# A change to a kernel

A Trainium2 kernel in raw Bass. Each change is traced through the code before it is run; then its result is given, and at the end why.

## The inputs

The reference program's inputs, by name, type and shape:

~~~text
x: float32 [32, 128, 128]
ctx_768: float32 [32, 77, 96]
g_xattn: float32 [1]
g_ffn: float32 [1]
L0_xattn_norm_g: float32 [128]
L0_xattn_norm_b: float32 [128]
L0_xattn_tnorm_g: float32 [96]
L0_xattn_tnorm_b: float32 [96]
L0_xattn_Wq: float32 [128, 128]
L0_xattn_bq: float32 [128]
L0_xattn_Wk: float32 [96, 128]
L0_xattn_bk: float32 [128]
L0_xattn_Wv: float32 [96, 128]
L0_xattn_bv: float32 [128]
L0_ffn_w_router: float32 [128, 8]
L0_ffn_w1: float32 [8, 128, 128]
L0_ffn_w2: float32 [8, 128, 128]
~~~

## The kernel

This version passes the check below. Parts that the changes do not touch are left out, as marked.

~~~python
from contextlib import ExitStack
import concourse.bass as bass
from concourse import mybir
ALU = mybir.AluOpType
ACT = mybir.ActivationFunctionType
AX = mybir.AxisListType
F32 = mybir.dt.float32
F32R = mybir.dt.float32r
U32 = mybir.dt.uint32
G = 4
CH = 4
SPLITS = 2
SLOTS = 4
EPS = 1e-5
def landed(s, par, dmas=1):
# ... lines 16 to 46 left out
def flamingo_kernel(nc, x, ctx, g_xattn, g_ffn, norm_g, norm_b, tnorm_g, tnorm_b,
                    Wq, bq, Wk, bk, Wv, bv, w_router, w1, w2, out):
    B, T, D = x.shape
    N, L = ctx.shape[1:]
    E = w_router.shape[1]
    H = 16
    HD = D // H
    S = B // G
    GT = G * T
    NP = N + 1
    J = CH
    QROWS = J * HD
    QR = 3 * QROWS
    Q_DMAS = 3
    MR = QR + SPLITS * J
    NC = H // CH
    VC = 2 * HD
    VT = 2 * VC
# ... lines 65 to 72 left out
    with ExitStack() as stack:
        def sb(name, shape, dt=F32):
            return stack.enter_context(nc.sbuf_tensor(name, shape, dt))
        def sem(name):
            return stack.enter_context(nc.semaphore(name))
        def sems(name, n):
            return [sem(f"{name}{i}") for i in range(n)]
        ident = sb("ident", [128, 128])
        ones = sb("ones", [SPLITS, G * NP])
        neg_half = sb("neg_half", [128, G])
        bq_rows = sb("bq_rows", [QR, NC])
        wq_rows = sb("wq_rows", [D, NC, QR])
# ... lines 85 to 90 left out
        wr = sb("wr", [D, E])
        w1_in = sb("w1_in", [D, E, D])
        w1_hi = sb("w1_hi", [D, E, D], F32R)
        w1_lo = sb("w1_lo", [D, E, D], F32R)
        w2s = sb("w2s", [D, E, D])
# ... lines 96 to 102 stand in the diff
        x_sb = sb("x_sb", [T, XB, G, D])
        ctx_sb = sb("ctx_sb", [N, 2, G, L])
        x_st = sb("x_st", [T, G, 6])
        c_st = sb("c_st", [N, G, 6])
        x_mv = sb("x_mv", [T, G, 2])
        c_mv = sb("c_mv", [N, G, 2])
        nrm = sb("nrm", [T, 4, G])
        xn = sb("xn", [T, G, D])
        cn = sb("cn", [N, G, L])
        xnT = sb("xnT", [D, GT])
        cnT = sb("cnT", [L + 1, G * N])
        q_hi = sb("q_hi", [D, GT], F32R)
        q_lo = sb("q_lo", [D, GT], F32R)
# ... lines 116 to 122 stand in the diff
        mT = sb("mT", [SPLITS * H, 2, T], F32R)
        LR = NC + 1
        p32 = sb("p32", [N, LR, CH * T])
# ... lines 126 to 152 left out
        bank_h = [ps("h_0"), ps("h_1")]
        bank_y = ps("y")
        bank_c = ps("c")
# ... lines 156 to 162 stand in the diff
        x_in, ctx_in = sems("x_in", 2), sems("ctx_in", 2)
        x_first, ctx_first = sems("x_first", 2), sems("ctx_first", 2)
        ab_ready, ab_taken = sems("ab_ready", 6), sems("ab_taken", 6)
        stats_d, norm_d, norm_p = sem("stats_d"), sem("norm_d"), sem("norm_p")
        zeroed, padded = sems("zeroed", 2), sem("padded")
        q_stacked, k_stacked, k_lo_stacked = sems("q_stacked", 2), sems("k_stacked", 2), sems("k_lo_stacked", 2)
        ones_made, ones_in, v_ones = sem("ones_made"), sems("ones_in", 2), sems("v_ones", 2)
        max_d = sem("max_d")
        m_in = sems("m_in", G)
        s2_ready = sem("s2_ready")
        p_done, pv_done, o_taken, o_turned = sem("p_done"), sem("pv_done"), sem("o_taken"), sem("o_turned")
        post_d, post_p, late_d = sem("post_d"), sem("post_p"), sem("late_d")
        low_d, low_p = sem("low_d"), sem("low_p")
        gate_d, gate_e, gate_p = sem("gate_d"), sem("gate_e"), sem("gate_p")
        g_stored = sems("g_stored", 2)
        g_in = [sems(f"g_in{par}_", len(GATE_CUTS) - 1) for par in range(2)]
        xT_done, hi_k, hi_q, v_done = sem("xT_done"), sem("hi_k"), sem("hi_q"), sem("v_done")
        h_ready, u_done, hs_done, y_done = sem("h_ready"), sem("u_done"), sem("hs_done"), sem("y_done")
        y_added = sem("y_added")
        relu_done, y_weighed, den_inverted = sem("relu_done"), sem("y_weighed"), sem("den_inverted")
# ... lines 183 to 188 stand in the diff
        block = stack.enter_context(nc.Block())
        def apart(eng):
            eng.sem_inc(held_apart, 1)
        ab_turns = ab_sequence(S)
        def ab(s, name):
            if (name, s) in SIDE:
                return SIDE[name, s]
            k = ab_turns[name, s]
            return k % 2, k // 2 + 1
# ... lines 198 to 203 left out
        def slots(i, par):
# ... lines 205 to 207 left out
            for j in range(SLOTS):
# ... lines 209 to 211 left out
                sf, d, (sp, ep), experts = ffn_units(i, j)
                held = (sp, sp % 2, ep) if exists(sp) else None
                ffn = (sf, par ^ d, held, experts if exists(sf) else (None,) * 3)
# ... lines 215 to 217 left out
        def exists(t):
            return 0 <= t < S
        def mark_values(eng, engine, par):
            eng.wait_ge(v_ones[par], ONES[par] - 2)
            for odd in range(2):
                k = VC * odd + HD
                engine.memset(vs[:, par].rearrange("n b (m o) k -> n o (b m) k", o=2)[:, odd, :, k:k + 1],
                              1.0).then_inc(v_ones[par], 1)
        def k_shared(s):
            return {0: 0, 1: J - 1}.get(s, J)
        def k_hi_landed(s, par):
            return 16 * sum(2 * J - k_shared(t) for t in range(par, s + 1, 2))
# ... lines 230 to 236 stand in the diff
        def spread(t):
            return exists(t) and not last(t)
        weigh_banks = [bank_c, bank_s2[0], bank_s2[1], bank_y]
        @block.sync
        def _(sp):
            def stack_k(s, par):
                if s >= 2:
                    sp.wait_ge(s2_ready, NC * G * (s - 1))
                    apart(sp)
                if s < 2:
                    sp.wait_ge(zeroed[par], ZEROED[par])
                sp.wait_ge(hi_k, s + 1)
                for term in (0, 2):
                    for i in range(J):
# ... lines 251 to 258 stand in the diff
                    sp.wait_ge(hi_q, s)
                else:
                    bank, n = ab(s, "q")
# ... lines 262 to 268 stand in the diff
                        .then_inc(q_stacked[par], 16)
            def max_rows(s, par, j):
                bank, n = ab(s, f"mT{j}")
                sp.wait_ge(ab_taken[bank], n)
                sp.dma_start(qs[QR:MR, par, :, T * j:T * j + T].bitcast(F32),
                             mT[:, j % 2, :].bitcast(F32)).then_inc(m_in[j], 16)
            def spread_gates(s, par):
                sp.wait_ge(gates_copied, s + 1)
                sp.dma_start(gates_dram[par].rearrange("e b t -> (e b) t"), gatesT[:, :]).then_inc(g_stored[par], 16)
            def broadcast_gates(s, par, part):
                if part == 0:
                    sp.wait_ge(g_stored[par], landed(s, par))
                e0, e1 = GATE_CUTS[part], GATE_CUTS[part + 1]
                src = gates_dram[par, e0:e1].rearrange("e b t -> (e b t)").rearrange("(o n) -> o n", o=1)
                sp.dma_start(gb[:, par, e0:e1].rearrange("p e n -> p (e n)"),
                             src.broadcast_to([D, (e1 - e0) * GT])).then_inc(g_in[par][part], 16)
            sp.dma_start(ctx_sb[:, 0], ctx_v[0]).then_inc(ctx_first[0], 16)
            for dst, src in ((wk_in[:, :], Wk), (col(TG, L), tnorm_g.rearrange("(n o) -> n o", o=1)),
                             (col(TB, L), tnorm_b.rearrange("(n o) -> n o", o=1))):
                with nc.allow_non_contiguous_dma(reason="short vectors"):
                    sp.dma_start(dst, src).then_inc(ctx_w, 16)
            for i in range(J):
                with nc.allow_non_contiguous_dma(reason="short vectors"):
                    sp.dma_start(vec[QROWS * i:QROWS * i + QROWS, BK:BK + 1],
                                 bk[QROWS * i:QROWS * i + QROWS].rearrange("(g d o) -> d g o", d=HD,
                                                                           o=1)).then_inc(bk_in, 16)
            for i in range(J // 2, J):
                with nc.allow_non_contiguous_dma(reason="short vectors"):
                    sp.dma_start(vec[QROWS * i:QROWS * i + QROWS, BQ:BQ + 1],
                                 bq[QROWS * i:QROWS * i + QROWS].rearrange("(g d o) -> d g o", d=HD,
                                                                           o=1)).then_inc(bq_in, 16)
            sp.dma_start(ctx_sb[:, 1], ctx_v[1]).then_inc(ctx_first[1], 16)
            sp.dma_start(x_sb[:, 1], x_v[1]).then_inc(x_first[1], 16)
            for dst, src in ((wv[0:L, :], Wv), (wv[L:L + 1, :], bv.rearrange("(o n) -> o n", o=1))):
                sp.dma_start(dst, src).then_inc(v_w, 16)
            def unit_rows(par):
                sp.wait_ge(zeroed[par], ZEROED[par])
# ... lines 306 to 313 stand in the diff
                    if near[2]:
                        max_rows(*near[2])
# ... lines 316 to 322 left out
                    if made:
                        stack_k(*made)
                        if made[0] >= 2:
                            stack_q(*made, 0)
# ... lines 327 to 338 stand in the diff
            for half in range(2):
                b = 2 * half
                sp.wait_ge(last_weighed, half + 1)
                sp.dma_start(out_v[S - 1][:, b:b + 2], y_out[:, (S - 1) % 2, b:b + 2]).then_inc(last_stored, 16)
            for par in range(2):
                sp.wait_ge(stored[par], 16 * (S // 2 - (par == (S - 1) % 2)))
            sp.wait_ge(last_stored, 16 * 2)
        @block.tensor
        def _(pe):
            def claim(s, name, free=False):
                bank, n = ab(s, name)
                if n > 1 and not free:
                    pe.wait_ge(ab_taken[bank], n - 1)
                return bank_ab[bank], ab_ready[bank]
            def transpose_ctx(s):
                pe.wait_ge(norm_d, at(NORM, s, "ctx_normed"))
                p, ready = claim(s, "ctxT")
                for b in range(G):
                    mm = nc.tensor.transpose(p[0:L, N * b:N * b + N], cn[:, b, :], ident[0:N, 0:N])
                mm.then_inc(ready, 1)
            def transpose_x(s):
                pe.wait_ge(norm_d, at(NORM, s, "x_normed"))
                p, ready = claim(s, "xT")
                for b in range(G):
                    mm = nc.tensor.transpose(p[:, T * b:T * b + T], xn[:, b, :], ident[:, :])
                mm.then_inc(ready, 1)
            def project_keys(s):
                bank, n = ab(s, "ctxT")
                pe.wait_ge(ab_taken[bank], n)
                if s == 0:
                    pe.wait_ge(w_made, 1)
                p, ready = claim(s, "k")
                nc.tensor.matmul(p[:, 0:G * N], wk[:, :], cnT[0:L, :], start=True, stop=True).then_inc(ready, 1)
            def project_queries(s):
                bank, n = ab(s, "xT")
                pe.wait_ge(ab_taken[bank], n)
                if s == 1:
                    pe.wait_ge(w_made, 6)
                p, ready = claim(s, "q")
                nc.tensor.matmul(p[:, :], wq[:, :], xnT[:, :], start=True, stop=True).then_inc(ready, 1)
# ... lines 379 to 383 left out
            def project_query_rows(s):
                bank, n = ab(s, "xT")
                pe.wait_ge(ab_taken[bank], n)
                pe.wait_ge(w_made, 5)
                for term in range(3):
                    for c in range(NC):
                        r = QROWS * term
                        mm = nc.tensor.matmul(bank_s2[0][r:r + QROWS, c:c + 1],
                                              ident[:, :].rearrange("p (m g) -> p g m", g=NC)[:, c, :], col(BQS),
                                              start=True, stop=True)
                mm.then_inc(bias_turned, 1)
                for c in range(NC):
                    nc.tensor.matmul(q_banks[c][0:QR, :], wq_rows[:, c, :], xnT[:, :],
                                     start=True, stop=True).then_inc(q_rows, 1)
            def project_values(s):
# ... lines 399 to 401 left out
                p, ready = claim(s, "v")
                for b in range(G):
                    mm = nc.tensor.matmul(p[0:N, D * b:D * b + D], cnT[:, N * b:N * b + N], wv[:, :],
                                          start=True, stop=True)
                mm.then_inc(ready, 1)
# ... lines 407 to 412 stand in the diff
                if j == 0 and c == 0:
                    stacked(s, par)
# ... lines 415 to 422 stand in the diff
                nc.tensor.transpose(p[0:SPLITS * H, 0:T],
                                    m_parts[:, :, :, :].rearrange("t i a c -> t (i a c)").bitcast(F32),
                                    ident[:, :]).then_inc(ready, 1)
            def scoresT(s, par, j, c):
                if s < 2 and (j, c) == (0, 0):
                    pe.wait_ge(ones_in[par], 16 * J)
                if c == 0:
                    pe.wait_ge(m_in[j], 16 * s + 16)
                m = NC * (G * s + j) + c
                if m >= 2:
# ... lines 433 to 439 stand in the diff
                n = G * s + j
                m = NC * n + c
                if c == 0:
                    if j == 0:
                        bank, k = ab(s, "v")
                        pe.wait_ge(v_done, s + 1)
                        pe.wait_ge(ab_taken[bank], k)
                    if s < 2 and j == 0:
                        pe.wait_ge(v_ones[par], ONES[par])
                    if n == 0:
                        pe.wait_ge(q_rows_made, NC)
                    if n > 0:
                        pe.wait_ge(post_d, at(POST, n - 1, "scaled"))
                if c == NC - 1 or n == G * S - 1:
                    pe.wait_ge(p_done, m + 1)
                r = T * (c // 2)
                for i in range(J):
                    mm = nc.tensor.matmul(bank_c[VT * i:VT * i + VT, r:r + T], vs[:, par, j, NC * i + c, :],
                                          p32[:, m % LR, T * i:T * i + T], start=(c == 0), stop=(c % 2 == 1),
                                          skip_group_check=True)
                mm.then_inc(pv_done, 1)
            def turn_heads(s, par, j):
                n = G * s + j
                pe.wait_ge(o_taken, n + 1)
                for r in range(2, 4):
                    mm = nc.tensor.transpose(bank_c[:, T * r:T * r + T], oT[:, T * r - 2 * T:T * r - T], ident[:, :])
                mm.then_inc(o_turned, 1)
            def turn(s, par, j):
                pe.wait_ge(post_d, at(POST, G * s + j, "normed"))
                p, ready = claim(s, f"turn{j}", j in (0, 3) and not last(s) and (s, j) != (0, 0))
# ... lines 470 to 476 stand in the diff
                nc.tensor.matmul(p[:, 0:E], xT32[:, j % 2, :], wr[:, :], start=True, stop=True).then_inc(ready, 1)
            def gates_turn(s):
# ... lines 479 to 495 left out
            def output(s, par, e):
                pe.wait_ge(hs_done, E * s + e + 1)
                for b in range(G):
                    mm = nc.tensor.matmul(bank_y[:, D * b:D * b + D], hs[:, e % 2, T * b:T * b + T], w2s[:, e, :],
                                          start=(e == 0 and b == 0), stop=(e == E - 1), skip_group_check=True)
                mm.then_inc(y_done, 1)
            def output_alone(s, par, e):
# ... lines 503 to 505 left out
                if e in (1, 2):
                    pe.wait_ge(p_done, NC * G * (s + 1))
# ... lines 508 to 512 left out
                for b in range(G):
                    mm = nc.tensor.matmul(p[:, D * b:D * b + D], hs[:, e % 2, T * b:T * b + T], w2s[:, e, :],
                                          start=True, stop=True)
                mm.then_inc(y_done, 1)
            pe.wait_ge(const_made, CONSTS)
            keep_on(bank_s2[1], 7)
            def closing(j, near, ffn):
                sf, pf, held, e = ffn
# ... lines 521 to 539 left out
            def step(i, par):
                for j, near, nxt, third, turned, made, ffn in slots(i, par):
                    sf, pf, held, e = ffn
# ... lines 543 to 633 left out
        def _(act):
            def evacuate_xT(s):
# ... lines 636 to 639 left out
                nc.scalar.activation(xnT[:, :], bank_ab[bank][:, :], ACT.Identity, bias=col(NB_),
                                     scale=col(NG)).then_inc(ab_taken[bank], 1)
            def evacuate_ctxT(s):
# ... lines 643 to 646 left out
                nc.scalar.activation(cnT[0:L, :], bank_ab[bank][0:L, 0:G * N], ACT.Identity, bias=col(TB, L),
                                     scale=col(TG, L)).then_inc(ab_taken[bank], 1)
            def max_store(s, par, j):
                bank, k = ab(s, f"mT{j}")
                act.wait_ge(ab_ready[bank], k)
                nc.scalar.activation(mT[:, j % 2, :], bank_ab[bank][0:SPLITS * H, 0:T],
                                     ACT.Copy).then_inc(ab_taken[bank], 1)
# ... lines 654 to 656 left out
            def evacuate_k(s, par):
                bank, n = ab(s, "k")
# ... lines 659 to 662 left out
                else:
                    act.wait_ge(bk_in, 16 * J)
                    act.wait_ge(padded, 1)
                nc.scalar.activation(k_hi[:, :, 0:N], bank_ab[bank][:, 0:G * N].rearrange("p (b n) -> p b n", n=N),
                                     ACT.Identity, bias=col(BK)).then_inc(hi_k, 1)
            def stack_first_k():
                act.wait_ge(zeroed[0], ZEROED[0])
# ... lines 670 to 677 stand in the diff
                act.wait_ge(ab_ready[bank], n)
                if s > 1:
                    act.wait_ge(q_stacked[1 - par], q_landed(s - 1, 1 - par))
                nc.scalar.activation(q_hi[:, :], bank_ab[bank][:, :], ACT.Identity,
                                     bias=col(BQS)).then_inc(hi_q, 1)
            def split_query_rows(s, par):
                act.wait_ge(bias_turned, 1)
                nc.scalar.activation(bq_rows[:, :], bank_s2[0][0:QR, 0:NC], ACT.Copy).then_inc(bias_in, 1)
                act.wait_ge(bias_in, 1)
                for c in range(NC):
                    act.wait_ge(q_rows, c + 1)
                    nc.scalar.activation(qs[0:QR, par, c, :], q_banks[c][0:QR, :], ACT.Identity,
                                         bias=bq_rows[:, c:c + 1]).then_inc(q_rows_hi, 1)
            def evacuate_v(s, par):
                bank, n = ab(s, "v")
                if s >= 2:
                    act.wait_ge(pv_done, NC * G * (s - 1))
# ... lines 695 to 697 left out
                for odd, done in enumerate((v_done, ab_taken[bank])):
                    k = VC * odd
                    nc.scalar.activation(vs[:, par].rearrange("n b (m o) k -> n o (b m) k", o=2)[:, odd, :, k:k + HD],
                                         bank_ab[bank][0:N, :].rearrange("n (m o d) -> n o m d", o=2, d=HD)[:, odd],
                                         ACT.Copy, scale=col(GX, N)).then_inc(done, 1)
            def evacuate_heads(s, par, j):
                act.wait_ge(pv_done, NC * (G * s + j) + NC)
                nc.scalar.activation(oT[:, :], bank_c[:, 0:2 * T], ACT.Copy).then_inc(o_taken, 1)
            def evacuate_turned(s, par, j):
                bank, n = ab(s, f"turn{j}")
                act.wait_ge(ab_ready[bank], n)
                nc.scalar.activation(xT32[:, j % 2, :], bank_ab[bank][:, 0:T], ACT.Copy).then_inc(xT_done, 1)
                nc.scalar.activation(x_hi[:, par, T * j:T * j + T], bank_ab[bank][:, 0:T],
                                     ACT.Copy).then_inc(ab_taken[bank], 1)
            def stack_q_rows(s, par):
# ... lines 713 to 720 stand in the diff
                                     ident[0:N, :].rearrange("n (o k) -> n o k", o=1)
                                     .broadcast_to([N, (some.stop - some.start) * H * VT // D, D]),
                                     ACT.Copy, scale=0.0).then_inc(v_ones[par], 1)
            def exponent(s, par, j, c):
                m = NC * (G * s + j) + c
                act.wait_ge(s2_ready, m + 1)
                src = bank_s2[c % 2][0:N, :]
# ... lines 728 to 739 left out
            def load_experts(dst, src, loaded):
                act.dma_start(dst, src).then_inc(loaded, 16)
            def prepare_experts(part):
                e = E // 2 * (part % 2)
                if part < 2:
                    act.wait_ge(first_in, 16)
# ... lines 746 to 752 stand in the diff
            def gate_exp(s):
                act.wait_ge(gate_d, at(GATE, s, "diff"))
                nc.scalar.activation(gt[:, 1, :], gt[:, 0, :], ACT.Exp).then_inc(gate_e, 1)
                nc.scalar.activation(gt[:, 2, :], gt[:, 0, :], ACT.Exp, scale=0.5).then_inc(gate_e, 1)
            act.dma_start(x_sb[:, 0], x_v[0]).then_inc(x_first[0], 16)
            for dst, src in ((col(GX), g_xattn.rearrange("(n o) -> n o", o=1).broadcast_to([128, 1])),
                             (col(GF), g_ffn.rearrange("(n o) -> n o", o=1).broadcast_to([128, 1]))):
# ... lines 760 to 765 left out
            for i in range(J // 2):
                with nc.allow_non_contiguous_dma(reason="short vectors"):
                    act.dma_start(vec[QROWS * i:QROWS * i + QROWS, BQ:BQ + 1],
                                  bq[QROWS * i:QROWS * i + QROWS].rearrange("(g d o) -> d g o", d=HD,
# ... lines 770 to 776 stand in the diff
                                     ACT.Copy, scale=0.0).then_inc(zeroed[1], 1)
            act.wait_ge(gains_in, 16 * 2)
            nc.scalar.activation(vec[:, GX:GX + 2], vec[:, GX:GX + 2], ACT.Tanh).then_inc(tanh_done, 1)
            act.wait_ge(tanh_done, 1)
            def step(i, par):
# ... lines 782 to 793 stand in the diff
                        evacuate_k(1, 1)
                        max_store(*near[2])
# ... lines 796 to 806 left out
                    if i >= S:
                        if near[-1]:
                            evacuate_heads(*near[-1])
                        for one in e[1:]:
                            if one is not None:
# ... lines 812 to 839 left out
                    if e[1] is not None and j != 2:
                        squared(sf, e[1])
# ... lines 842 to 850 left out
                        gate_rows(i - 1)
                    if e[1] is not None and j == 2:
# ... lines 853 to 859 stand in the diff
                    if turned:
                        evacuate_xT(turned[0])
# ... lines 862 to 869 left out
        def _(dve):
# ... lines 871 to 918 left out
            def low_keys(s, par):
                bank, n = ab(s, "k")
# ... lines 921 to 923 left out
                nc.vector.scalar_tensor_tensor(out=k_lo[:, :, 0:N],
                                               in0=bank_ab[bank][:, 0:G * N].rearrange("p (b n) -> p b n", n=N),
                                               scalar=col(BK), in1=k_hi[:, :, 0:N].bitcast(F32), op0=ALU.add,
                                               op1=ALU.subtract).then_inc(ab_taken[bank], 1)
                yield
# ... lines 929 to 934 stand in the diff
                yield
            def low_query_rows(s, par):
                r = 2 * QROWS
                for c in range(NC):
                    dve.wait_ge(q_rows_hi, c + 1)
                    nc.vector.scalar_tensor_tensor(out=qs[r:QR, par, c, :], in0=q_banks[c][r:QR, :],
                                                   scalar=bq_rows[r:QR, c:c + 1], in1=qs[r:QR, par, c, :].bitcast(F32),
                                                   op0=ALU.add, op1=ALU.subtract).then_inc(q_rows_made, 1)
                    yield
            def maximum(s, par, j):
                n = G * s + j
                for c, u in enumerate("abcd"):
                    bank, k = ab(s, f"s1{u}{j}")
                    dve.wait_ge(ab_ready[bank], k)
                    nc.vector.tensor_reduce(negm[:, :, c],
                                            bank_ab[bank][:, 0:J * NP].rearrange("t (i n) -> t i n", n=NP)[:, :, 0:N],
                                            AX.X, ALU.max, negate=True).then_inc(ab_taken[bank], 1)
                    yield
                for bank, k in {b: k for b, k in (ab(s, f"s1{u}{j}") for u in "abcd")}.items():
                    dve.wait_ge(ab_taken[bank], k)
# ... lines 955 to 960 left out
            def attended(s, par, j):
# ... lines 962 to 964 left out
                nc.vector.reciprocal(rden[:, :].rearrange("t (h o) -> t h o", o=1),
                                     view[:, :, HD:HD + 1]).then_inc(post_d, 1)
# ... lines 967 to 975 left out
                nc.vector.tensor_tensor(x1[:, s % 3, j, :].rearrange("t (i r e) -> t i r e", i=J, r=2),
                                        x_sb[:, s % XB, j, :].rearrange("t (i r e) -> t i r e", i=J, r=2),
                                        o[:, :].rearrange("t (r i e) -> t i r e", i=J, r=2), ALU.add).then_inc(post_d, 1)
# ... lines 979 to 991 left out
            def low_x(s, par, j):
                bank, k = ab(s, f"turn{j}")
                dve.wait_ge(ab_taken[bank], k)
                nc.vector.tensor_tensor(x_lo[:, par, T * j:T * j + T], xT32[:, j % 2, :],
                                        x_hi[:, par, T * j:T * j + T].bitcast(F32), ALU.subtract).then_inc(low_d, 1)
            def routed(s, par, j):
# ... lines 998 to 1002 left out
                nc.vector.tensor_copy(logits[:, j, :], bank_ab[bank][:, 0:E]).then_inc(ab_taken[bank], 1)
            def gate(s):
                bank, k = ab(s, "route3")
                dve.wait_ge(ab_taken[bank], k)
# ... lines 1007 to 1047 left out
            def gated(s, par, e):
                n = E * s + e
                if e in GATE_CUTS:
                    dve.wait_ge(g_in[par][GATE_CUTS.index(e)], landed(s, par))
                dve.wait_ge(h_ready, n + 1)
                nc.vector.scalar_tensor_tensor(out=u[:, e % 2, :], in0=bank_h[e % 2][:, :], scalar=0.0,
                                               in1=gb[:, par, e, :], op0=ALU.max, op1=ALU.mult).then_inc(u_done, 1)
# ... lines 1055 to 1089 left out
            nc.vector.memset(ones[:, :], 1.0).then_inc(ones_made, 1)
            nc.vector.memset(cnT[L:L + 1, :], 1.0).then_inc(ones_made, 1)
            nc.vector.memset(ks[:, 0, 2:4].bitcast(F32), 0.0).then_inc(zeroed[0], 1)
            nc.vector.memset(k_hi[:, :, N:NP].bitcast(F32), 0.0).then_inc(padded, 1)
            nc.vector.memset(k_lo[:, :, N:NP].bitcast(F32), 0.0).then_inc(padded, 1)
# ... lines 1095 to 1097 left out
            nc.vector.tensor_copy(wk[:, :].rearrange("c (i d g) -> c i d g", i=J, d=HD),
                                  wk_in[:, :].rearrange("c (i g d) -> c i d g", i=J, d=HD)).then_inc(w_made, 1)
# ... lines 1100 to 1106 left out
            dve.wait_ge(bq_in, 16 * J)
# ... lines 1108 to 1112 left out
            def closing(j, near, ffn, gating, post):
                sf, pf, held, e = ffn
# ... lines 1115 to 1132 left out
            def step(i, par):
                for j, near, nxt, third, turned, made, ffn in slots(i, par):
                    sf, pf, held, e = ffn
# ... lines 1136 to 1195 left out
                    gated_first = (i, j) in ((S - 2, 2), (S - 2, 3), (S - 1, 1), (S - 1, 3))
# ... lines 1197 to 1208 left out
                    if j == 1:
                        take(gating, 3)
                        if e[1] is not None and not gated_first:
                            gated(sf, pf, e[1])
# ... lines 1213 to 1220 left out
                        if e[2] is not None:
                            gated(sf, pf, e[2])
                        take(prepare)
                    if j == 2:
                        take(post, 2)
# ... lines 1226 to 1235 stand in the diff
                        if e[2] is not None:
                            gated(sf, pf, e[2])
                        take(prepare)
                    if j == 3:
# ... lines 1240 to 1242 left out
                        if e[1] is not None and not gated_first:
                            gated(sf, pf, e[1])
                        if near[-1] and i < S - 1:
                            normalise2(*near[-1])
                        if e[2] is not None:
                            gated(sf, pf, e[2])
# ... lines 1249 to 1258 left out
        def _(pool):
# ... lines 1260 to 1275 left out
            def low_x(s, par, j):
                bank, k = ab(s, f"turn{j}")
                pool.wait_ge(ab_taken[bank], k)
# ... lines 1279 to 1287 left out
            def load(s, par):
                pool.wait_ge(norm_d, at(NORM, s - 2, "x_normed"))
                apart(pool)
                pool.dma_start(ctx_sb[:, par], ctx_v[s]).then_inc(ctx_in[par], 16)
                if s >= XB:
                    pool.wait_ge(post_d, at(POST, G * (s - XB) + G - 1, "x1"))
                    apart(pool)
                pool.dma_start(x_sb[:, s % XB], x_v[s]).then_inc(x_in[par], 16)
            def stack_low_k(s, par):
                if s >= 2:
                    pool.wait_ge(s2_ready, NC * G * (s - 1))
                    apart(pool)
                if s < 2:
                    pool.wait_ge(zeroed[par], ZEROED[par])
                bank, n = ab(s, "k")
                pool.wait_ge(ab_taken[bank], n)
# ... lines 1304 to 1317 stand in the diff
                pool.wait_ge(y_added, s + 1)
                apart(pool)
# ... lines 1320 to 1327 left out
            nc.gpsimd.memset(ks[:, 0, 0:2].bitcast(F32), 0.0).then_inc(zeroed[0], 1)
# ... lines 1329 to 1331 left out
            def step(i, par):
                for j, near, nxt, third, turned, made, ffn in slots(i, par):
# ... lines 1334 to 1345 left out
                    if near[-2] and not last(near[-2][0]):
                        low_x(*near[-2])
# ... lines 1348 to 1361 stand in the diff
                        low_expert(2 * part + 1)
                    if j == 2 and exists(i - 2) and not last(i - 2):
                        store(i - 2, par)
# ... lines 1365 to 1383 left out
~~~

## The check

Each version is built for the chip and then run in the instruction-level simulator with its race detector on. The run must end, and the outputs must be finite and agree with the reference within bounds. A version can fail by a data race, a semaphore race, a deadlock, NaN or inf, wrong values, a read of memory that it has not written, or a refusal by the build. The simulator fills memory that was never written with NaN and refuses most reads of bytes that still belong to an earlier tile.

## Change 1, to the kernel above

~~~diff
--- before.py
+++ after.py
@@ -96,7 +96,7 @@
         vec = sb("vec", [128, 10])
         CONSTS, ONES, WEIGHTS = 11, (3, 4), 3
         CTX_WEIGHTS, X_WEIGHTS, ZEROED = 3, 3, (2, 2 * NC)
-        PREPARING = {(0, 2): (2,), (0, 3): (3,)}
+        PREPARING = {(1, 0): (2,), (1, 1): (3,)}
         NG, NB_, BQ, BK, TG, TB, GX, GF, BQS = range(9)
         def col(i, n=128):
             return vec[0:n, i:i + 1]
@@ -116,7 +116,7 @@
         k_hi = sb("k_hi", [D, G, NP], F32R)
         k_lo = sb("k_lo", [D, G, NP], F32R)
         qs = sb("qs", [MR, 2, NC, GT], F32R)
-        ks = sb("ks", [MR, 2, NC, J, G * NP], F32R)
+        ks = sb("ks", [MR, 2, NC, G, J, NP], F32R)
         vs = sb("vs", [N, 2, G, H, VT])
         negm = sb("negm", [T, J, NC])
         m_parts = sb("m_parts", [T, J, SPLITS, NC], F32R)
@@ -156,7 +156,7 @@
         bank_ab = [ps("ab_0"), ps("ab_1"), bank_h[0], bank_h[1], bank_y, bank_c]
         ctx_w, x_w, v_w, gains_in = sem("ctx_w"), sem("x_w"), sem("v_w"), sem("gains_in")
         bk_in, bq_in, w1_split = sem("bk_in"), sem("bq_in"), sem("w1_split")
-        experts_in, first_in = sem("experts_in"), sem("first_in")
+        experts_in, first_in, router_in = sem("experts_in"), sem("first_in"), sem("router_in")
         const_made = sem("const_made")
         w_made, experts_made, experts_low = sem("w_made"), sem("experts_made"), sem("experts_low")
         tanh_done = sem("tanh_done")
@@ -183,6 +183,7 @@
         stored = sems("stored", 2)
         gates_turned, gates_copied = sem("gates_turned"), sem("gates_copied")
         bias_turned, bias_in = sem("bias_turned"), sem("bias_in")
+        q_lo_stacked = sem("q_lo_stacked")
         q_rows, q_rows_hi, q_rows_made = sem("q_rows"), sem("q_rows_hi"), sem("q_rows_made")
         last_weighed, last_stored = sem("last_weighed"), sem("last_stored")
         held_apart = sem("held_apart")
@@ -230,7 +231,7 @@
         def k_lo_landed(s, par):
             return 16 * sum(J + k_shared(t) for t in range(par, s + 1, 2))
         def q_landed(s, par):
-            return 16 * Q_DMAS * (s // 2 if par == 0 else s // 2 + 1)
+            return 16 * Q_DMAS * (s // 2 if par == 0 else s // 2 + 1) - 16 * (par == 1)
         q_banks = [bank_c, bank_h[0], bank_h[1], bank_y]
         def last(t):
             return t == S - 1
@@ -251,8 +252,8 @@
                         if term == 2 and (i < k_shared(s) or (s == 0 and i > 0)):
                             continue
                         r = QROWS * term + HD * i
-                        sp.dma_start(ks[r:r + HD, par, :, i, :].bitcast(F32),
-                                     k_hi[QROWS * i:QROWS * i + QROWS].rearrange("p b n -> p (b n)").bitcast(F32))\
+                        sp.dma_start(ks[r:r + HD, par, :, :, i, :].rearrange("p c b n -> p (c b) n").bitcast(F32),
+                                     k_hi[QROWS * i:QROWS * i + QROWS].bitcast(F32))\
                             .then_inc(k_stacked[par], 16)
             def stack_q(s, par, a):
                 if a == 0:
@@ -262,7 +263,7 @@
                     sp.wait_ge(ab_taken[bank], n)
                 src = q_lo if a else q_hi
                 for term in ((0, 1), (2,))[a]:
-                    if term == 1 and s < 3:
+                    if term == 1 and s == 2:
                         continue
                     r = QROWS * term
                     sp.dma_start(qs[r:r + QROWS, par].bitcast(F32), src[:, :].bitcast(F32))\
@@ -306,8 +307,9 @@
                 sp.wait_ge(ones_made, 1)
                 for i in range(J):
                     r = QR + SPLITS * i
-                    sp.dma_start(ks[r:r + SPLITS, par, :, i, :].bitcast(F32),
-                                 ones[:, :].rearrange("p (o n) -> p o n", o=1).broadcast_to([SPLITS, NC, G * NP]))\
+                    sp.dma_start(ks[r:r + SPLITS, par, :, :, i, :].rearrange("p c b n -> p (c b) n").bitcast(F32),
+                                 ones[:, 0:NP].rearrange("p (o n) -> p o n", o=1)
+                                 .broadcast_to([SPLITS, NC * G, NP]))\
                         .then_inc(ones_in[par], 16)
             def step(i, par):
                 for j, near, nxt, third, turned, made, ffn in slots(i, par):
@@ -327,12 +329,9 @@
                             stack_q(*made, 1)
                         if i == -2:
                             unit_rows(0)
-                            sp.dma_start(wr[:, :], w_router).then_inc(experts_in, 16)
+                            sp.dma_start(wr[:, :], w_router).then_inc(router_in, 16)
                     if (i, j) == (-1, 2):
                         stack_k(1, 1)
-                    if (i, j) == (-1, 3):
-                        stack_q(1, 1, 0)
-                        stack_q(1, 1, 1)
                     if (i, j) == (0, 0):
                         unit_rows(1)
             steps(step)
@@ -407,6 +406,8 @@
             def stacked(s, par):
                 pe.wait_ge(k_stacked[par], k_hi_landed(s, par))
                 pe.wait_ge(k_lo_stacked[par], k_lo_landed(s, par))
+                if s == 1:
+                    pe.wait_ge(q_lo_stacked, 16)
                 if s >= 1:
                     pe.wait_ge(q_stacked[par], q_landed(s, par))
             def scores(s, par, j, c):
@@ -415,8 +416,9 @@
                 if j == 0 and s == 0:
                     pe.wait_ge(q_rows_made, c + 1)
                 p, ready = claim(s, f"s1{'abcd'[c]}{j}")
-                nc.tensor.matmul(p[:, 0:J * NP].rearrange("t (i n) -> t i n", n=NP), qs[0:QR, par, c, T * j:T * j + T],
-                                 ks[0:QR, par, c, :, NP * j:NP * j + NP], start=True, stop=True).then_inc(ready, 1)
+                nc.tensor.matmul(p[:, 0:J * NP], qs[0:QR, par, c, T * j:T * j + T],
+                                 ks[0:QR, par, c, j].rearrange("p i n -> p (i n)"), start=True,
+                                 stop=True).then_inc(ready, 1)
             def max_turn(s, par, j):
                 pe.wait_ge(max_d, at(MAXP, G * s + j, "lo"))
                 p, ready = claim(s, f"mT{j}", True)
@@ -433,7 +435,7 @@
                     pe.wait_ge(p_done, m - 1)
                 p = bank_s2[c % 2]
                 for i in range(J):
-                    mm = nc.tensor.matmul(p[0:N, T * i:T * i + T], ks[:, par, c, i, NP * j:NP * j + N],
+                    mm = nc.tensor.matmul(p[0:N, T * i:T * i + T], ks[:, par, c, j, i, 0:N],
                                           qs[:, par, c, T * j:T * j + T], start=True, stop=True)
                 mm.then_inc(s2_ready, 1)
             def values(s, par, j, c):
@@ -470,7 +472,7 @@
                 nc.tensor.transpose(p[:, 0:T], xn2[:, :], ident[:, :]).then_inc(ready, 1)
             def route(s, par, j):
                 if (s, j) == (0, 0):
-                    pe.wait_ge(experts_in, 16 * 2)
+                    pe.wait_ge(router_in, 16)
                 if last(s):
                     pe.wait_ge(xT_done, G * s + j + 1)
                 p, ready = claim(s, f"route{j}")
@@ -670,8 +672,8 @@
                 act.wait_ge(hi_k, 1)
                 for i in range(1, J):
                     r = 2 * QROWS + HD * i
-                    act.dma_start(ks[r:r + HD, 0, :, i, :].bitcast(F32),
-                                  k_hi[QROWS * i:QROWS * i + QROWS].rearrange("p b n -> p (b n)").bitcast(F32))\
+                    act.dma_start(ks[r:r + HD, 0, :, :, i, :].rearrange("p c b n -> p (c b) n").bitcast(F32),
+                                  k_hi[QROWS * i:QROWS * i + QROWS].bitcast(F32))\
                         .then_inc(k_stacked[0], 16)
             def evacuate_q(s, par):
                 bank, n = ab(s, "q")
@@ -713,8 +715,10 @@
                 if s >= 2:
                     act.wait_ge(s2_ready, NC * G * (s - 1))
                 act.wait_ge(hi_q, s)
-                act.dma_start(qs[QROWS:2 * QROWS, par].bitcast(F32), q_hi[:, :].bitcast(F32))\
-                    .then_inc(q_stacked[par], 16)
+                for term in ((0, 1) if s == 1 else (1,)):
+                    r = QROWS * term
+                    act.dma_start(qs[r:r + QROWS, par].bitcast(F32), q_hi[:, :].bitcast(F32))\
+                        .then_inc(q_stacked[par], 16)
             def clear_some(par, some):
                 nc.scalar.activation(vs[:, par, some].rearrange("n b h v -> n (b h v)")
                                      .rearrange("n (o k) -> n o k", k=D),
@@ -746,7 +750,7 @@
                     nc.scalar.activation(w1_hi[:, e:e + E // 2, :], w1_in[:, e:e + E // 2, :],
                                          ACT.Copy).then_inc(w1_split, 1)
                 else:
-                    act.wait_ge(experts_in, 16 * 2)
+                    act.wait_ge(experts_in, 16)
                     act.wait_ge(tanh_done, 1)
                     nc.scalar.activation(w2s[:, e:e + E // 2, :], w2s[:, e:e + E // 2, :], ACT.Copy,
                                          scale=col(GF)).then_inc(experts_made, 1)
@@ -770,7 +774,7 @@
                                                                             o=1)).then_inc(bq_in, 16)
             act.wait_ge(const_made, 2)
             for c, half in ((2, 1), (3, 0), (3, 1)):
-                nc.scalar.activation(ks[:, 1, c, 2 * half:2 * half + 2].rearrange("p i n -> p (i n)")
+                nc.scalar.activation(ks[:, 1, c, 2 * half:2 * half + 2].rearrange("p b i n -> p (b i n)")
                                      .rearrange("p (o k) -> p o k", k=MR),
                                      ident[0:MR, 0:MR].rearrange("p (o k) -> p o k", o=1)
                                      .broadcast_to([MR, 2 * G * NP // MR, MR]),
@@ -782,12 +786,11 @@
                 for j, near, nxt, third, turned, made, ffn in slots(i, par):
                     sf, pf, held, e = ffn
                     squared = relu_square if last(sf) else square
-                    if (i, j) == (-1, 0):
-                        load_experts(w1_in[:, :, :], w1.rearrange("e c d -> c e d"), first_in)
                     if (i, j) == (-1, 1):
                         clear_some(0, slice(0, G))
                         evacuate_v(0, 0)
                         evacuate_ctxT(1)
+                        load_experts(w1_in[:, :, :], w1.rearrange("e c d -> c e d"), first_in)
                         clear_some(1, slice(0, G // 2))
                         continue
                     if (i, j) == (-1, 2):
@@ -853,7 +856,7 @@
                         squared(sf, e[1])
                     for part in PREPARING.get((i, j), ()):
                         prepare_experts(part)
-                    if (i, j) == (0, 0):
+                    if (i, j) == (0, 2):
                         load_experts(w2s[:, :, :], w2.rearrange("e d c -> d e c"), experts_in)
                     if e[2] is not None:
                         squared(sf, e[2])
@@ -929,6 +932,8 @@
             def low_queries(s, par):
                 bank, n = ab(s, "q")
                 dve.wait_ge(hi_q, s)
+                if s == 2:
+                    dve.wait_ge(q_lo_stacked, 16)
                 nc.vector.scalar_tensor_tensor(out=q_lo[:, :], in0=bank_ab[bank][:, :], scalar=col(BQS),
                                                in1=q_hi[:, :].bitcast(F32), op0=ALU.add,
                                                op1=ALU.subtract).then_inc(ab_taken[bank], 1)
@@ -1226,10 +1231,10 @@
                         if exists(i - 2) and i < S - 2:
                             finish(i - 2, par)
                         take(post)
+                        if e[1] is not None and not gated_first:
+                            gated(sf, pf, e[1])
                         if i == S - 1:
                             normalise2(*near[-1])
-                        if e[1] is not None and not gated_first:
-                            gated(sf, pf, e[1])
                         take(prepare, 2)
                         if near[3] and i > 0:
                             take(tops_of(near[3]))
@@ -1304,14 +1309,19 @@
                 apart(pool)
                 for i in range(J):
                     r = QROWS + HD * i
-                    pool.dma_start(ks[r:r + HD, par, :, i, :].bitcast(F32),
-                                   k_lo[QROWS * i:QROWS * i + QROWS].rearrange("p b n -> p (b n)").bitcast(F32))\
+                    pool.dma_start(ks[r:r + HD, par, :, :, i, :].rearrange("p c b n -> p (c b) n").bitcast(F32),
+                                   k_lo[QROWS * i:QROWS * i + QROWS].bitcast(F32))\
                         .then_inc(k_lo_stacked[par], 16)
                 for i in range(k_shared(s)):
                     r = 2 * QROWS + HD * i
-                    pool.dma_start(ks[r:r + HD, par, :, i, :].bitcast(F32),
-                                   k_hi[QROWS * i:QROWS * i + QROWS].rearrange("p b n -> p (b n)").bitcast(F32))\
+                    pool.dma_start(ks[r:r + HD, par, :, :, i, :].rearrange("p c b n -> p (c b) n").bitcast(F32),
+                                   k_hi[QROWS * i:QROWS * i + QROWS].bitcast(F32))\
                         .then_inc(k_lo_stacked[par], 16)
+            def stack_first_low_q():
+                bank, n = ab(1, "q")
+                pool.wait_ge(ab_taken[bank], n)
+                apart(pool)
+                pool.dma_start(qs[2 * QROWS:QR, 1].bitcast(F32), q_lo[:, :].bitcast(F32)).then_inc(q_lo_stacked, 16)
             def zero_keys(c, half):
                 nc.gpsimd.memset(ks[:, 1, c, 2 * half:2 * half + 2].bitcast(F32), 0.0).then_inc(zeroed[1], 1)
             def store(s, par):
@@ -1348,14 +1358,16 @@
                     if j == (1 if i == 0 else 0) and i != -1 and third:
                         norm_rstd(third[0], "ctx")
                         norm_rstd(third[0], "x")
-                    if j == 0 and i > 0 and exists(i + 3):
+                    if j == (1 if i == 1 else 0) and i > 0 and exists(i + 3):
                         load(i + 3, 1 - par)
                     if made:
                         stack_low_k(*made)
-                    if (i, j) in ((-1, 3), (0, 1)):
-                        load(i + 3, 1 - par)
-                    if (i, j) == (-1, 3):
+                    if (i, j) == (0, 0):
                         mark_values(pool, nc.gpsimd, 1)
+                        stack_first_low_q()
+                        load(2, 0)
+                    if (i, j) == (0, 1):
+                        load(3, 1)
                     if (i, j) in ((0, 0), (0, 1), (0, 2), (1, 0)):
                         part = ((0, 0), (0, 1), (0, 2), (1, 0)).index((i, j))
                         low_expert(2 * part)
~~~

### Trace

1. The hunks in order:
- `PREPARING`: `w2s` scaling moves from (0,2),(0,3) to (1,0),(1,1).
- `ks`: from [MR,2,NC,J,G*NP] to [MR,2,NC,G,J,NP].
- New semaphores `router_in` and `q_lo_stacked`.
- `q_landed`: 16 less for par 1.
- `stack_k`, `unit_rows`, `stack_first_k`, `stack_low_k`: destinations follow the new layout.
- `stack_q`: skips term 1 only at s == 2, and SP no longer stacks s = 1.
- `wr` load increments `router_in`.
- `stacked`: extra wait on `q_lo_stacked`. `scores` and `scoresT`: new indices. `route`: waits `router_in`.
- `stack_q_rows`: two terms for s = 1.
- `prepare_experts`: waits 16. The zeroing Copy is renamed. The `w1` and `w2` loads move later.
- `low_queries`: extra wait for s = 2.
- DVE, j == 2: `gated` goes before `normalise2`.
- Pool: `stack_first_low_q` is new; `mark_values(1)`, `load(2,0)` and `load(4,0)` move.

2. Layout of `ks`. Assume D = 128: H = 16, HD = 8, J = G = NC = 4, QROWS = 32, QR = 96, MR = 104. The size per partition is unchanged, because J*G*NP = G*J*NP. Does `"p c b n -> p (c b) n"` merge legally? The c step is G*J*NP = 16NP and the b step is J*NP = 4NP, so c = 4 steps of b and one 16-count dim of step 4NP covers both.

3. Do the element orders agree? The source `k_hi[32i:32i+32]` is [32, 4, NP]. Source row r, group b is flat block 4r+b. The destination is [8, 16, NP], with flat block 16p+4c+b. Hence p = r//4 and c = r%4. That is the mapping of the old pair, [32, 4NP] into [8, 4, 4NP]. The last dim is contiguous on both sides, and partitions step only in dim 0, as the Trainium skill's DMA rules demand. The element counts are 128NP each.

4. Readers. `scores` takes `ks[0:QR, par, c, j]`, [96, 4, NP], contiguous and flattened as (i n). The output `p[:, 0:J * NP]` has i outer and n inner, which is how `maximum` views it with `"t (i n) -> t i n"`. `scoresT` takes `ks[:, par, c, j, i, 0:N]`; batch j and head i match the writers' b and i positions. No index is swapped.

5. Zeroing. The memsets slice dim 2 for par 0, `ks[:, 0, 0:2]` and `2:4`, whole c planes. For par 1 the halves `2*half:2*half+2` now mean b instead of i, each 2*4*NP elements, the same bytes as before. The ACT Copy broadcasts 2*G*NP/MR blocks of MR; 2*J*NP is the same number. Every byte off the written blocks is still zeroed, and `ZEROED` stays (2, 8). The `unit_rows` source [2, 16, NP] is `ones[:, 0:NP]` broadcast; the destination is [2, 16, NP].

6. Counts on `q_stacked`. For par 1, s = 1, ACT issues terms 0 and 1, giving 32; `q_landed(1,1)` = 48*1-16 = 32. For s = 3, SP issues terms 0, 1 and 2 (the skip is only s == 2), so 32+48 = 80; `q_landed(3,1)` = 96-16 = 80. For s = 2, par 0: SP gives terms 0 and 2, ACT gives term 1, total 48; `q_landed(2,0)` = 48. For s = 4 it is 96, with all three from SP. Was `stack_q_rows(1,1)` called at all? The old SP skipped term 1 for s = 1 while 48 was required, so the passing version had that call.

7. Who orders term 2 for s = 1? Pool waits `ab_taken[bank] >= n` for `ab(1,"q")`, which `low_queries` increments when it has written `q_lo`; then the DMA writes `qs[64:96, 1]`, 128 rows into [32, 4, GT]. PE waits `q_lo_stacked >= 16` in `stacked(1)` before its first read. The semaphore has one DMA, so 16 is unambiguous.

8. Can `q_lo` or `q_hi` be overwritten too early? `q_landed(1,1)` no longer covers the `q_lo` read. `evacuate_q(2)` waits `q_stacked[1] >= 32`, which covers `q_hi`. `low_queries(2)` now waits `q_lo_stacked >= 16`, which covers `q_lo`. For s = 3, the wait for 48 on `q_stacked[0]` includes term 2 of s = 2, and `low_queries(3)` follows `hi_q >= 3`. Both closed.

9. `wr` and `w2s`. The only printed waits on the old 32 are in `route` and `prepare_experts`; each now waits 16 on its own semaphore with one DMA. On ACT the `w2s` load at (0,2) comes before the scaling at (1,0) and (1,1). Does an `output` for s = 0 come before the scaling? The wait on `experts_made` stands in left-out lines. `store(i - 2, par)` at j == 2 and `gate_rows(i - 1)` in step i place the first expert work of s = 0 late in step 1, after (1,1). The `w1` load moves to (-1,1); its waiter `prepare_experts(0)` has no printed call site, and none stands in the (-1,1) branch, which ends in `continue`.

10. Pool order at (0,0): `mark_values(1)` waits `v_ones[1] >= 2` from ACT clears, the first of which is issued at (-1,1). Then comes the wait for `low_queries(1)`, then `load(2, 0)`. Could DVE need s = 2 data before it issues `low_queries(1)`? Previously SP waited for that same increment at (-1,3), before it ran slot (0,0). `norm_rstd` for the third set in step 0 is at (0,1), after the load. The position of the DVE statistics is left out; no cycle shows in print.

11. `load(4, 0)` at (1,1) keeps its waits and is merely later; `norm_rstd` at (1,0) comes ahead of it. `load(3,1)` keeps its place.

12. DVE at (S-1,2): `gated` now waits `h_ready` before `normalise2`. A cycle would arise only if PE issued that expert's hidden matmul behind the `turn` of the same chunk. The PE slot body is left out. At j == 3 the printed order for i < S-1 is already `gated` before `normalise2`. The increments go to `u_done` and `post_d` separately, so no count moves.

13. Weighing: no printed count or index disagrees. The riskiest new access is the Pool DMA of `q_lo` into `qs[64:96, 1]`, closed by `pe.wait_ge(q_lo_stacked, 16)` for the reader and `dve.wait_ge(q_lo_stacked, 16)` for the next writer. What remains is a possible deadlock from the reordered queues in unseen slot bodies. The forecast is a pass.

Verdict before the run: it passes the check (chance of passing: 77 in 100).

### Result

The version passed the check. It also gave the right result on a Trainium2 chip.

## Why change 1 passed

A near version deadlocked:

~~~text
DeadlockException: Deadlock detected!
simulate(): machine quiescent with 11 timeline(s) still parked — deadlock:
  Core 0: PE waits for ACT, ACT waits for PE.
  Core 0: PE is stuck at I-516 (EventSemaphore, just before kernel.py:479): experts_in (Sem107) is 16 and must be >= 32. ACT I-3050 (DMACopy, kernel.py:745) would add 16, but comes 5 instructions after I-3041, where ACT is stuck.
  Core 0: ACT is stuck at I-3041 (Activation, kernel.py:732): s2_ready (Sem156) is 9 and must be >= 10. PE I-524 (Matmult, kernel.py:438) would add 1, but comes 6 instructions after I-516, where PE is stuck; 118 more instructions would add to it.
[cut]
~~~

From that version to this one:

~~~diff
--- before.py
+++ after.py
@@ -157,5 +157,5 @@
         ctx_w, x_w, v_w, gains_in = sem("ctx_w"), sem("x_w"), sem("v_w"), sem("gains_in")
         bk_in, bq_in, w1_split = sem("bk_in"), sem("bq_in"), sem("w1_split")
-        experts_in, first_in = sem("experts_in"), sem("first_in")
+        experts_in, first_in, router_in = sem("experts_in"), sem("first_in"), sem("router_in")
         const_made = sem("const_made")
         w_made, experts_made, experts_low = sem("w_made"), sem("experts_made"), sem("experts_low")
@@ -330,5 +330,5 @@
                         if i == -2:
                             unit_rows(0)
-                            sp.dma_start(wr[:, :], w_router).then_inc(experts_in, 16)
+                            sp.dma_start(wr[:, :], w_router).then_inc(router_in, 16)
                     if (i, j) == (-1, 2):
                         stack_k(1, 1)
@@ -473,5 +473,5 @@
             def route(s, par, j):
                 if (s, j) == (0, 0):
-                    pe.wait_ge(experts_in, 16 * 2)
+                    pe.wait_ge(router_in, 16)
                 if last(s):
                     pe.wait_ge(xT_done, G * s + j + 1)
@@ -751,5 +751,5 @@
                                          ACT.Copy).then_inc(w1_split, 1)
                 else:
-                    act.wait_ge(experts_in, 16 * 2)
+                    act.wait_ge(experts_in, 16)
                     act.wait_ge(tanh_done, 1)
                     nc.scalar.activation(w2s[:, e:e + E // 2, :], w2s[:, e:e + E // 2, :], ACT.Copy,
~~~

The easiest break is the late `w2s` load. ACT now issues it at `(i, j) == (0, 2)`, behind exponents that wait for PE's `s2_ready`. The first `route` must therefore not depend on it. This holds because `wr` has its own semaphore: SP loads it under `i == -2` with `.then_inc(router_in, 16)`, and PE waits `pe.wait_ge(router_in, 16)`.

In the near version both loads raised `experts_in`, and `route` waited for 32. The message shows 16 reached. The missing 16 belonged to ACT's I-3050, 5 instructions after I-3041. I-3041 needed `s2_ready` at 10 but found 9. PE's I-524 would add it, 6 instructions after the stuck I-516. `s2_ready` at 10 is `exponent` with m = 9, so s = 0, j = 2, c = 1; by the message it stands 5 instructions ahead of the load.

In the original kernel the same 32 was harmless: the load stood at (0, 0), ahead of that exponent.

Separate counts also keep the scaling right: `act.wait_ge(experts_in, 16)` can now be met only by the `w2s` load. The rule, from code and message: an engine must not wait for an increment that another engine issues only after work the first still owes.

The trace in hindsight. The forecast was right. Step 9 comes nearest to the deciding place: it finds one DMA and a wait of 16 on each of `router_in` and `experts_in`, and it names `route` as a waiter on the old 32. It treats the split as counting, and does not ask which exponents precede the load on ACT or what the old wait in `route` would do with the load moved, so the cycle is not traced. Steps 6 to 8 recount correctly: 32 and 80 for par 1, 48 for s = 2, and `q_lo` guarded for reader and next writer. Steps 9, 10 and 12 rest partly on left-out slot bodies. The pass in the simulator settles their deadlock doubts for this configuration, and the chip run gave the right result.

To carry over. When a DMA is moved later on an engine's queue, list every wait its increment feeds, including waits for another tensor that shares the semaphore, and check that none stands on an engine whose later work the moved DMA's queue needs first.
